# A change to a kernel

A Trainium2 kernel in raw Bass for eight cores. Each change is traced through the code before it is run; then its result is given, and at the end why.

## The inputs

From the reference program:

~~~python
kernel_name = 'mk_metaformer_d1_conv_nchw384_898b98'
~~~

The reference program's inputs, by name, type and shape, before any split over the cores:

~~~text
x: float32 [4, 384, 64, 64]
L0_conv_ln_w: float32 [96]
L0_conv_ln_b: float32 [96]
L0_conv_w_qkv: float32 [128, 96]
L0_conv_bn1_g: float32 [128]
L0_conv_bn1_b: float32 [128]
L0_conv_bn1_m: float32 [128]
L0_conv_bn1_v: float32 [128]
L0_conv_w_proj: float32 [384, 384]
L0_conv_bn2_g: float32 [384]
L0_conv_bn2_b: float32 [384]
L0_conv_bn2_m: float32 [384]
L0_conv_bn2_v: float32 [384]
L0_ffn_c_fc_1: float32 [1536, 32]
L0_ffn_c_fc_2: float32 [1, 12]
L0_ffn_c_proj_1: float32 [32, 1536]
L0_ffn_c_proj_2: float32 [12, 1]
~~~

## The kernel

This version passes the check below. Parts that the changes do not touch are left out, as marked.

~~~python
from contextlib import ExitStack
from itertools import chain
import numpy as np
import concourse.bass as bass
from concourse import mybir
F32, F16, BF16 = mybir.dt.float32, mybir.dt.float16, mybir.dt.bfloat16
ALU = mybir.AluOpType
ACT = mybir.ActivationFunctionType
AX = mybir.AxisListType
ds = bass.ds
B, C, H, W = 4, 384, 64, 64
N = H * W
CORES = 8
SHARES = CORES // B
OWN = N // SHARES
P = 128
PD, QK = 96, 16
QKV = 2 * QK + PD
KT = C // P
CH = 512
NCH = N // CH
NG = OWN // CH
TPC = CH // P
SKIP = C - PD
NT = N // P
DFF, DR, DB = 1536, 32, 12
JT = DFF // P
NSTK = 6 * QK
NROW = NSTK + 3
VP = 2 * PD + 2
VN = 2 * PD + 1
KPU = 2
NU = NT // KPU
UW = KPU * CH
RING = 4
LN_IN_EPS, LN_ATTN_EPS, LN_FFN_EPS, BN_EPS = 1e-6, 1e-5, 1e-5, 1e-5
F16_TOP = 2.0 ** 14
SKIP_SCALE = 2.0 ** 9
U_SCALE = 2.0 ** 9
W_TOP = 2.0 ** 12
TINY = 1e-30
SCALE = QK ** -0.5
EXP_SHIFT = 10 / SCALE
POOL_LOW = tuple(i for i in range(NU) if i not in (2, 7, 12))
DVE_HIGH = (2, 7)
DVE_LOW = tuple(i for i in range(NU) if i not in POOL_LOW)
ACT_HIGH = tuple(i for i in range(NU) if i not in DVE_HIGH)
NMX = TPC * NCH
LEAD = 3
SKIP_AT = (1, 3, 4, 7)
assert len(SKIP_AT) == NG
MAX_AT = [2, 0, 3, 3, 2, 2, 0, 3, 3, 3, 1, 0, 3, 3, 2, 2]
MAX_ROWS_AT = 11
FINISH_AT = (3, 5, 8, 13, 14)
LAST_FINISH_AT = (3, 5, 8, 10, 11)
assert len(FINISH_AT) == TPC + 1
MAX_EARLY = sum(MAX_AT[MAX_ROWS_AT:])
assert sum(MAX_AT) == NMX
N_QKV_LOADS, N_LOADS = 4, 14
TERMS = 3 * KT
PRODUCTS_AHEAD = (6, 6, 6, 0)
PRODUCTS_AT = [5] * 6 + [2] * 2 + [5, 5, 4, 3] + [2] * 6 + [3] * 6 + [3] * 3
assert sum(PRODUCTS_AHEAD) + sum(PRODUCTS_AT) == (NG - 1) * TPC * TERMS
DOWN_AFTER, Z_COPY_AFTER, Z_TURN_AFTER, LAST_TURN_AT = 6, 15, 19, (8, 10, 11)
EARLY_TURNS = {0: (0, 0, 5), 1: (0, 1, 4), 2: (0, 2, 5), 3: (1, 0, 4), 4: (1, 1, 5), 5: (1, 2, 4)}
EARLY_PRODUCTS, PRODUCTS_FROM = 6, 6
EARLY_OUT = (8, 9, 11, 12)
NORMALISE_AT, SPLIT_AT = 13, 15
WP_SCALED_AT, WP_HIGH_AT, WP_LOW_AT = (0, 4), (0, 8), (2, 13)
FC_HIGH_AT, FC_LOW_AT, FOLD_AT, SHIFT_AT = (1, 6), (2, 15), (3, 2), (3, 5)
MXC = NMX + 2
UP_BANKS = (0, 1, 2)
Z_BANK = 3
TILE_BANKS = (4, 5, 7)
TURN_BANK = 6
Z_AT = CH // 2
RESULTS_POOL = ((0, 1, 2, 3), (0, 1, 2, 3), (), (3,))
RESULTS_DVE = ((), (), (0, 1, 2, 3), (0, 1, 2))
LAST_STORES = (0, 3, 1, 2)
FIRST_MAX_BANKS = (4, 5, 6)
ROW_BANK, SET_UP_BANK = 3, 7
def first_max_bank(c, t):
    return FIRST_MAX_BANKS[(c * TPC + t) % len(FIRST_MAX_BANKS)]
def tile_bank(q, t):
    return TILE_BANKS[t % 2] if q == 0 else TILE_BANKS[((q - 1) * TPC + t) % len(TILE_BANKS)]
def u_bank(q):
    return Z_BANK if q == 0 else TURN_BANK
def max_tiles_at(i):
    first = sum(MAX_AT[MAX_ROWS_AT:i]) if i >= MAX_ROWS_AT else MAX_EARLY + sum(MAX_AT[:i])
    return range(first, first + MAX_AT[i])
def build(nc, A):
    ctx = ExitStack()
    with ctx:
        def sb(name, shape, dt=F32):
            return ctx.enter_context(nc.sbuf_tensor(name, shape, dt))
        def sem(name):
            return ctx.enter_context(nc.semaphore(name))
# ... lines 98 to 107 left out
        wp_raw = sb("wp_raw", [P, KT, C])
        fc_raw = sb("fc_raw", [P, DFF])
        fc1 = sb("fc1", [3 * DR, DFF], F16)
        p1t = sb("p1t", [P, JT, DR])
        p2_row = sb("p2_row", [P, C])
        sum_parts = sb("sum_parts", [P, DR])
        fold = sb("fold", [P, C])
        gelu_scale = sb("gelu_scale", [P, 1])
        binv_row = sb("binv_row", [P, C])
        shift_row = sb("shift_row", [P, C])
        tops = sb("tops", [P, 4])
        top = sb("top", [P, 8])
        col_scale = sb("col_scale", [P, KT])
        ks = sb("ks", [P, N], BF16)
        qs = sb("qs", [P, OWN], BF16)
        vs = sb("vs", [P, NT, VP], F16)
        xm_hi = sb("xm_hi", [P, NG * TPC, C], F16)
        xm_lo = sb("xm_lo", [P, NG * TPC, C], F16)
        xtok = sb("xtok", [P, NCH, TPC, C])
        wide = sb("wide", [P, N])
        xch = wide[0:PD, :]
        cent = wide[:, 0:TPC * C].rearrange("p (t c) -> p t c", t=TPC)
        xc = [half_kb.bitcast(F16).rearrange("p (k a n) -> p k a n", k=KT, a=2)
              for half_kb in (wide[:, TPC * C:2 * TPC * C], fc_raw[:, :])]
        zs = wide[:, 3072:3584]
        pool32 = sb("pool32", [P, 8192])
        p32 = pool32[:, 0:RING * UW].rearrange("p (r n) -> p r n", r=RING)
# ... lines 135 to 165 left out
        ztok = sb("ztok", [P, 2, TPC, DR])
# ... lines 167 to 180 left out
        ps = ctx.enter_context(nc.psum_tensor("ps", [P, 8, 512], F32))
        def bank16(b, dt):
            return ps[:, b, :].bitcast(dt)
# ... lines 184 to 189 left out
        tau_ready = sem("tau_ready")
        tops_ready = sem("tops_ready")
        row_copied = sem("row_copied")
        wp_scaled = sem("wp_scaled")
        wp_high = sem("wp_high")
        fc_high = sem("fc_high")
        shift_step = sem("shift_step")
        mean_scaled = sem("mean_scaled")
        wp_ready = sem("wp_ready")
        residual_ready = sem("residual_ready")
        set_up = sem("set_up")
        w_qkv_ready = sem("w_qkv_ready")
        qkv_loaded = sem("qkv_loaded")
        fc_ready = sem("fc_ready")
        x_arrived = [sem(f"x_arrived{j}") for j in range(NCH)]
        a_stat = sem("a_stat")
        a_eps = sem("a_eps")
        a_var = sem("a_var")
        a_rstd = sem("a_rstd")
# ... lines 209 to 217 left out
        skip_f = sem("skip_f")
# ... lines 219 to 238 left out
        x1_ready = sem("x1_ready")
# ... lines 240 to 242 left out
        centred = sem("centred")
        folded = sem("folded")
        c_rstd = sem("c_rstd")
        u_split = sem("u_split")
        ut_ready = sem("ut_ready")
        ut_copied = sem("ut_copied")
        h_ready = sem("h_ready")
        g_ready = sem("g_ready")
        z_ready = sem("z_ready")
        z_copied = sem("z_copied")
        down_done = sem("down_done")
        zt_ready = sem("zt_ready")
        zt_copied = sem("zt_copied")
        spread_dve = sem("spread_dve")
        spread_pool = sem("spread_pool")
        out_dve = sem("out_dve")
        out_pool = sem("out_pool")
        stored = sem("stored")
        xtok_v = A["xtok"].rearrange("(t p) c -> p t c", p=P)
        out_v = A["out"].rearrange("(t p) c -> p t c", p=P)
        block = ctx.enter_context(nc.Block())
        @block.sync
        def _(sp):
            sp.dma_start(raw_qkv[:, :], A["w_qkv"]).then_inc(qkv_loaded, 16)
            sp.dma_start(ln[:, :], A["ln"].partition_broadcast(P)).then_inc(qkv_loaded, 16)
            for j in range(NCH):
                if j == 1:
                    sp.wait_ge(qkv_loaded, 16 * N_QKV_LOADS)
                if j == 3:
                    sp.wait_ge(w_loaded, 16 * N_LOADS)
                sp.dma_start(xch[:, ds(j * CH, CH)], A["x"][:, ds(j * CH, CH)]).then_inc(x_arrived[j], 16)
                sp.dma_start(xtok[:, j, :, :], xtok_v[:, j * TPC:(j + 1) * TPC, :]).then_inc(x_arrived[j], 16)
            for q in range(NG - 1):
                if RESULTS_POOL[q]:
                    sp.wait_ge(out_pool, sum(len(r) for r in RESULTS_POOL[:q + 1]))
                if RESULTS_DVE[q]:
                    sp.wait_ge(out_dve, sum(len(r) for r in RESULTS_DVE[:q + 1]))
                sp.dma_start(out_v[:, q * TPC:(q + 1) * TPC, :], xtok[:, q, :, :]).then_inc(stored, 16)
            dve_before, pool_before = (sum(len(r) for r in of[:NG - 1]) for of in (RESULTS_DVE, RESULTS_POOL))
            for t in LAST_STORES:
                if t in RESULTS_POOL[-1]:
                    sp.wait_ge(out_pool, pool_before + RESULTS_POOL[-1].index(t) + 1)
                else:
                    sp.wait_ge(out_dve, dve_before + RESULTS_DVE[-1].index(t) + 1)
                sp.dma_start(out_v[:, (NG - 1) * TPC + t, :], xtok[:, NG - 1, t, :]).then_inc(stored, 16)
            sp.wait_ge(stored, 16 * (NG - 1 + TPC))
        @block.tensor
        def _(pe):
            mm = pe.matmul
            def set_up_qkv():
                pe.wait_ge(w1_ready, 1)
                pe.transpose(ps[0:PD, SET_UP_BANK, 0:P], w1, ident[:, :])
                mm(ps[:, ROW_BANK, 0:P], ones[:, :], diag[:, :], start=True, stop=True).then_inc(set_pe, 1)
            def set_up_scales():
                pe.wait_ge(tau_ready, 1)
                for k in range(KT):
                    mm(ps[:, ROW_BANK, k * P:(k + 1) * P], ones[:, :], diag_bn[:, k, :], start=True, stop=True)
                mm(ps[0:PD, SET_UP_BANK, 0:1], ident[:, 2 * QK:], sc[:, 3:4], start=True, stop=True)
                pe.transpose(ps[0:4, SET_UP_BANK, 8:8 + P], tops[:, :], ident[:, :]).then_inc(set_pe, 1)
            def set_up_tops():
                pe.wait_ge(tops_ready, 1)
                mm(ps[:, SET_UP_BANK, 256:260], ones[0:4, :], diag_top, start=True, stop=True).then_inc(set_pe, 1)
            def qkv_products(j):
                pe.wait_ge(x_arrived[j], 32)
                if j >= 2:
                    pe.wait_ge(qkv_scaled, j - 1)
                for t in range(TPC):
                    last = mm(ps[:, j % 2, t * QKV:(t + 1) * QKV], xch[:, j * CH + t * P:j * CH + (t + 1) * P], w_qkv[:, :],
                              start=True, stop=True)
                last.then_inc(qkv_ready, 1)
# ... lines 313 to 325 left out
            def max_tile(gq, g, idx):
                t, c = divmod(idx, NCH)
                pe.wait_ge(mx_free, gq * MXC + idx + 1)
                mm(ps[:, 4 + idx % 2, :], qs[0:NSTK, ds(g * CH + t * P, P)], ks[0:NSTK, c * CH:(c + 1) * CH],
                   start=True, stop=True).then_inc(mx_ready, 1)
            def first_max_chunk(c):
                pe.wait_ge(stk_copied, c + 1)
                for t in range(TPC):
                    n = c * TPC + t
                    pe.wait_ge(mx_free, n + 3 - len(FIRST_MAX_BANKS))
                    mm(ps[:, first_max_bank(c, t), :], qs[0:NSTK, t * P:(t + 1) * P], ks[0:NSTK, ds(c * CH, CH)],
                       start=True, stop=True).then_inc(mx_ready, 1)
            def max_rows(gq):
                pe.wait_ge(mx_free, gq * MXC + NMX + 1)
                pe.wait_ge(nm_step, (gq + 1) * 6)
                for t in range(TPC):
                    last = pe.transpose(bank16(4, BF16)[0:3, t * P:(t + 1) * P], nms[:, t, :], ident_b[:, :])
                last.then_inc(mx_ready, 1)
# ... lines 344 to 353 left out
            def values(gq, i, between=None):
                if i in POOL_LOW:
                    pe.wait_ge(low_pool, (gq + 1) * len(POOL_LOW) + (POOL_LOW.index(i) + 1))
                else:
                    pe.wait_ge(low_dve, (gq + 1) * len(DVE_LOW) + (DVE_LOW.index(i) + 1))
                if i == 0 and gq >= 1:
                    pe.wait_ge(acs_ready, gq * 2)
# ... lines 361 to 378 left out
                    def next_max():
                        if tiles and i < MAX_ROWS_AT and left >= 1:
                            max_tile(gq + 1, g + 1, tiles.pop(0))
                        if tiles and i > MAX_ROWS_AT and left >= 2:
                            max_tile(gq + 2, g + 2, tiles.pop(0))
# ... lines 384 to 414 left out
            def project(q):
                terms = [(part, k, w) for k in range(KT) for part, w in ((0, wp_hi), (0, wp_lo), (1, wp_hi))]
                for t in range(TPC):
                    bk = ps[:, tile_bank(q, t), 0:C]
                    for n, (part, k, w) in enumerate(terms):
                        if n == 0:
# ... lines 421 to 427 left out
                            elif q == 0 or q == 1 and t < 2:
                                pe.wait_ge(x1_ready, q * TPC + t - 1)
                            else:
                                pe.wait_ge(x1_ready, q * TPC + t + 1 - len(TILE_BANKS))
                        last = mm(bk, xc[q % 2][:, k, part, t * P:(t + 1) * P], w[:, k, :], start=(n == 0), stop=(n == TERMS - 1))
                        if n == TERMS - 1:
                            last.then_inc(y_ready, 1)
                        yield
            def turn_u(q):
                pe.wait_ge(u_split, (q + 1) * 4)
                if q >= 1:
                    pe.wait_ge(xt_copied, NG * KT)
                for t in range(TPC):
                    last = pe.transpose(bank16(u_bank(q), F16)[0:3 * DR, t * P:(t + 1) * P], us[:, q % 2, t, :], ident_h[:, :])
                last.then_inc(ut_ready, 1)
            def up(q, j):
                n = q * JT + j
                if j == 0:
                    pe.wait_ge(ut_copied, q + 1)
                    pe.wait_ge(wp_ready, 2)
                if n < len(UP_BANKS):
                    pe.wait_ge(xt_copied, 2 * KT + n + 1)
                pe.wait_ge(g_ready, n + 1)
                mm(ps[:, UP_BANKS[n % len(UP_BANKS)], :], fc1[:, j * P:(j + 1) * P], uc[:, q % 2, :], start=True, stop=True
                   ).then_inc(h_ready, 1)
            def down(q, r):
                pe.wait_ge(g_ready, q * JT + 4 * r + 4 + len(UP_BANKS))
                if r == 0 and q >= 1:
                    pe.wait_ge(z_copied, q)
                for c in range(4):
                    last = mm(ps[c * DR:(c + 1) * DR, Z_BANK, :], p1t[:, 4 * r + c, :], gel[:, 4 * r + c, :],
                              start=(r == 0), stop=(r == JT // 4 - 1), tile_position=(0, c * DR))
                last.then_inc(down_done, 1)
            def turn_z(q):
                pe.wait_ge(z_copied, q + 1)
                if q >= 1:
                    pe.wait_ge(zt_copied, q)
                for t in range(TPC):
                    last = mm(ps[:, TURN_BANK, Z_AT + t * DR:Z_AT + (t + 1) * DR], zs[:, t * P:(t + 1) * P], sum_parts[:, :],
                              start=True, stop=True)
                last.then_inc(zt_ready, 1)
            def phase_c():
                products = chain(*(project(q) for q in range(1, NG)))
                for n in range(NG * JT + Z_TURN_AFTER - JT + 1):
                    q, j = divmod(n, JT)
                    if j == 0 and q < NG:
                        turn_u(q)
                        for _ in range(PRODUCTS_AHEAD[q]):
                            next(products)
                    if q < NG:
                        up(q, j)
                    if n in LAST_TURN_AT:
                        turn_input(NG - 1, LAST_TURN_AT.index(n), TURN_BANK)
                    if n < len(PRODUCTS_AT):
                        for _ in range(PRODUCTS_AT[n]):
                            next(products)
                    done, step = divmod(n - DOWN_AFTER, 4)
                    if step == 0 and 0 <= done < NG * JT // 4:
                        down(*divmod(done, JT // 4))
                    if n >= Z_TURN_AFTER and (n - Z_TURN_AFTER) % JT == 0:
                        turn_z((n - Z_TURN_AFTER) // JT)
            def phase_b():
                pe.wait_ge(v_lo, NCH)
                max_rows(0)
                for i in range(LEAD):
                    scores(0, 0, i)
                    for idx in range(MAX_EARLY * i // LEAD, MAX_EARLY * (i + 1) // LEAD):
                        max_tile(1, 1, idx)
                for g in range(NG):
                    group(g, g, min(2, NG - 1 - g))
# ... lines 498 to 513 left out
        def _(act):
# ... lines 515 to 548 left out
            def skip_values(j):
# ... lines 550 to 553 left out
                for t in range(TPC):
                    last = act.activation(skip[:, s, t, :], xtok[:, j, t, PD:C], ACT.Relu,
                                          bias=skip_b[:, s, t:t + 1], scale=skip_s[:, s, t:t + 1])
                last.then_inc(skip_f, 1)
                act.wait_ge(skip_f, j + 1)
                act.activation(xm_hi[:, ds(j * TPC, TPC), PD:C], skip[:, s, :, :], ACT.Copy).then_inc(skip_hi, 1)
            def stack_k(j):
                s = j % 2
                act.wait_ge(qk_split, 3 * (j + 1))
                if j >= 2:
                    act.wait_ge(stk_turned, j - 1)
                for lo, n in ((0, 3), (3, 2), (5, 1)):
                    last = act.activation(stk[:, s, :, lo * QK:(lo + n) * QK].rearrange("p t (l c) -> p t l c", l=n),
                                          parts[:, s, :, 0:n, QK:2 * QK], ACT.Copy)
                last.then_inc(k_stacked, 1)
            def copy_stacks(j):
                act.wait_ge(stk_turned, j + 1)
                src = bank16(2, BF16)
                last = act.activation(ks[0:NROW, ds(j * CH, CH)], src[0:NROW, 0:CH], ACT.Copy)
                if j < NG:
                    last = act.activation(qs[0:NSTK, ds(j * CH, CH)], src[0:NSTK, CH:2 * CH], ACT.Copy)
                last.then_inc(stk_copied, 1)
            def exponentials(gq, i):
# ... lines 577 to 584 left out
                if j in POOL_LOW:
                    act.wait_ge(low_pool, (gq + (1 if i >= RING else 0)) * len(POOL_LOW) + (POOL_LOW.index(j) + 1))
                else:
                    act.wait_ge(low_dve, (gq + (1 if i >= RING else 0)) * len(DVE_LOW) + (DVE_LOW.index(j) + 1))
                act.activation(p32[:, i % RING, :].rearrange("p (h n) -> p h n", h=KPU), scores, ACT.Exp,
                               scale=SCALE).then_inc(exp_done, 1)
            def group(g):
                for i in range(NU):
                    exponentials(g, i)
                    if (g, i) == WP_HIGH_AT:
                        act.wait_ge(wp_scaled, 1)
                        act.activation(wp_hi[:, :, :], wp_raw[:, :, :], ACT.Copy, scale=top[:, 5:6]).then_inc(wp_high, 1)
                    if (g, i) == FC_HIGH_AT:
                        act.activation(fc1[:, :], fc_raw[0:3 * DR, :], ACT.Copy, scale=top[0:3 * DR, 7:8]).then_inc(fc_high, 1)
            def gelu(q, j):
                n = q * JT + j
                act.wait_ge(h_ready, n + 1)
                if q >= 1 and j % 4 == 0:
                    act.wait_ge(down_done, (q - 1) * (JT // 4) + j // 4 + 1)
                act.activation(gel[:, j, :], ps[:, UP_BANKS[n % len(UP_BANKS)], :], ACT.Gelu, scale=gelu_scale[:, 0:1]).then_inc(g_ready, 1)
            def copy_z(q):
                act.wait_ge(down_done, (q + 1) * (JT // 4))
                if q >= 1:
                    act.wait_ge(zt_ready, q)
                act.activation(zs[:, :], ps[:, Z_BANK, :], ACT.Copy).then_inc(z_copied, 1)
            def copy_turned(q, k, bank):
                act.wait_ge(xt_ready, q * KT + k + 1)
                act.activation(xc[q % 2][:, k, :, :].rearrange("p a n -> p (a n)"), bank16(bank, F16),
                               ACT.Copy).then_inc(xt_copied, 1)
            def phase_c():
                for k in range(KT):
                    copy_turned(2, k, UP_BANKS[k])
                for n in range(NG * JT + Z_COPY_AFTER - JT + 1):
                    q, j = divmod(n, JT)
                    if q < NG:
                        gelu(q, j)
                    if n in LAST_TURN_AT:
                        copy_turned(NG - 1, LAST_TURN_AT.index(n), TURN_BANK)
                    if n >= Z_COPY_AFTER and (n - Z_COPY_AFTER) % JT == 0:
                        copy_z((n - Z_COPY_AFTER) // JT)
            def copy_row():
                act.wait_ge(set_pe, 2)
                act.activation(binv_row[:, :], ps[:, ROW_BANK, 0:C], ACT.Copy).then_inc(row_copied, 1)
            act.wait_ge(set_dve, 1)
            act.activation(table[:, :], ones[:, 0:1], ACT.Exp)
# ... lines 630 to 647 left out
        def _(v):
# ... lines 649 to 652 left out
            def link(ins):
                steps[0] += 1
                ins.then_inc(set_dve, 1)
                v.wait_ge(set_dve, steps[0])
            def set_up_identities():
                link(v.tensor_copy(ident_h[:, :], ident[:, :]))
                link(v.tensor_copy(ident_b[:, :], ident[:, :]))
# ... lines 660 to 711 left out
            def set_up_tops():
                link(v.memset(col_scale[:, :], 1.0 / SKIP_SCALE))
                v.wait_ge(set_pe, 2)
                link(v.tensor_copy(col_scale[0:PD, 0:1], ps[0:PD, SET_UP_BANK, 0:1]))
                link(v.tensor_reduce(sc[0:4, 13:14], ps[0:4, SET_UP_BANK, 8:8 + P], AX.X, ALU.max))
                link(v.tensor_scalar(diag_top, ident[0:4, 0:4], sc[0:4, 13:14], None, ALU.mult))
                v.sem_inc(tops_ready, 1)
            def set_up_bounds():
                v.wait_ge(set_pe, 3)
                link(v.tensor_copy(top[:, 0:4], ps[:, SET_UP_BANK, 256:260]))
                link(v.tensor_scalar(top[:, 4:5], top[:, 0:1], top[:, 2:3], top[:, 3:4], ALU.mult, ALU.mult))
                v.tensor_scalar(top[:, 4:5], top[:, 4:5], TINY, 1.0 / W_TOP, ALU.max, ALU.mult)
                link(v.tensor_scalar(top[:, 6:7], top[:, 1:2], TINY, 1.0 / F16_TOP, ALU.max, ALU.mult))
                v.reciprocal(top[:, 5:6], top[:, 4:5])
                link(v.reciprocal(top[:, 7:8], top[:, 6:7]))
                v.sem_inc(set_up, 1)
            def late_set_up(at):
                if at == WP_SCALED_AT:
# ... lines 730 to 732 left out
                    last.then_inc(wp_scaled, 1)
                if at == WP_LOW_AT:
                    v.wait_ge(wp_high, 1)
                    v.scalar_tensor_tensor(wp_lo[:, :, :], wp_raw[:, :, :], top[:, 5:6], wp_hi[:, :, :],
                                           ALU.mult, ALU.subtract).then_inc(wp_ready, 1)
                if at == FC_LOW_AT:
                    v.wait_ge(fc_high, 1)
                    v.scalar_tensor_tensor(fc1[DR:2 * DR, :], fc_raw[DR:2 * DR, :], top[DR:2 * DR, 7:8], fc1[DR:2 * DR, :],
                                           ALU.mult, ALU.subtract).then_inc(wp_ready, 1)
                if at == FOLD_AT:
                    link(v.tensor_reduce(sc[:, 7:8], fold[:, :], AX.X, ALU.max, apply_absolute_value=True))
                    link(v.tensor_scalar(sc[:, 8:9], sc[:, 7:8], TINY, 1.0 / U_SCALE, ALU.max, ALU.mult))
                    link(v.reciprocal(sc[:, 9:10], sc[:, 8:9]))
                    link(v.tensor_scalar(fold[:, :], fold[:, :], sc[:, 9:10], None, ALU.mult))
                    v.tensor_tensor(gelu_scale[:, :], top[:, 6:7], sc[:, 8:9], ALU.mult).then_inc(wp_ready, 1)
                if at == SHIFT_AT:
                    v.wait_ge(shift_step, 1)
                    v.wait_ge(skip_f, 1)
                    v.tensor_tensor(xtok[:, 0, :, :], xtok[:, 0, :, :],
                                    shift_row[:, :].unsqueeze(1).to_broadcast([P, TPC, C]), ALU.add).then_inc(residual_ready, 1)
            def sums(j):
                s = j % 2
                v.wait_ge(x_arrived[j], 32)
                if j >= 2:
                    v.wait_ge(a_stat, (j - 1) * 2)
                for t in range(TPC):
                    v.bn_stats(bst[:, s, t, 0, :], xtok[:, j, t, 0:PD])
                    last = v.bn_stats(bst[:, s, t, 1, :], xtok[:, j, t, PD:C])
                last.then_inc(a_stat, 1)
            def moments(j):
                s = j % 2
                v.wait_ge(a_stat, j * 2 + 1)
                v.sem_inc(passed, 1)
                for t in range(TPC):
                    v.bn_aggr(mv[:, j, t, 0, :], bst[:, s, t, :, :].rearrange("p a n -> p (a n)"))
                    last = v.bn_aggr(mv[:, j, t, 1, :], bst[:, s, t, 0, :])
                last.then_inc(a_stat, 1)
            def input_variance(j):
                v.wait_ge(a_stat, j * 2 + 2)
                if j >= 2:
                    v.wait_ge(a_rstd, j - 1)
                v.tensor_scalar(var[:, j % 2, 0, :], mv[:, j, :, 0, 1], LN_IN_EPS, None, ALU.add).then_inc(a_eps, 1)
            def attention_variance(j):
                v.wait_ge(a_eps, j + 1)
                v.scalar_tensor_tensor(var[:, j % 2, 1, :], var[:, j % 2, 0, :], LN_ATTN_EPS, mv[:, j, :, 1, 1],
                                       ALU.mult, ALU.add).then_inc(a_var, 1)
            def bias_qk(j):
                s = j % 2
# ... lines 781 to 786 left out
                v.tensor_tensor(qkf[:, s, :, :], qkvf[:, s, :, 0:2 * QK],
                                bias_qkv[:, 0:2 * QK].unsqueeze(1).to_broadcast([P, TPC, 2 * QK]),
                                ALU.add).then_inc(qk_biased, 1)
                v.wait_ge(qk_biased, 2 * j + 1)
                v.tensor_copy(parts[:, s, :, 0, :], qkf[:, s, :, :]).then_inc(qk_biased, 1)
            def skip_scales(j):
                s = j % 2
                if j >= 2:
                    v.wait_ge(skip_f, j - 1)
                v.tensor_scalar(skip_s[:, s, :], rstd[:, j, 0, :], SKIP_SCALE, None, ALU.mult).then_inc(a_skip, 1)
                v.wait_ge(a_skip, j * 2 + 1)
                v.scalar_tensor_tensor(skip_b[:, s, :], mv[:, j, :, 0, 0], -1.0, skip_s[:, s, :],
                                       ALU.mult, ALU.mult).then_inc(a_skip, 1)
            def stack_q(j):
                s = j % 2
                v.wait_ge(qk_split, 3 * (j + 1))
                if j >= 2:
                    v.wait_ge(stk_turned, j - 1)
                for part, (lo, n) in enumerate(((0, 3), (3, 2), (5, 1))):
                    last = v.tensor_copy(stk[:, s, :, P + lo * QK:P + (lo + n) * QK].rearrange("p t (l c) -> p t l c", l=n),
                                         parts[:, s, :, part:part + 1, 0:QK].to_broadcast([P, TPC, n, QK]))
                last.then_inc(q_stacked, 1)
            def max_tile(gq, idx):
                t, c = divmod(idx, NCH)
                v.wait_ge(mx_ready, gq * (NMX + 1) + idx + 1)
                v.tensor_reduce(mxp[:, t, c:c + 1], ps[:, 4 + idx % 2, :], AX.X, ALU.max).then_inc(mx_free, 1)
            def first_max(c, t):
                v.wait_ge(mx_ready, c * TPC + t + 1)
                v.tensor_reduce(mxp[:, t, c:c + 1], ps[:, first_max_bank(c, t), :], AX.X, ALU.max).then_inc(mx_free, 1)
            def max_parts(gq):
                v.wait_ge(mx_free, gq * MXC + NMX + 2)
                v.tensor_reduce(nmr[:, :], mxp[:, :, :], AX.X, ALU.max, negate=True).then_inc(nm_step, 1)
                v.wait_ge(nm_step, gq * 6 + 1)
                v.tensor_scalar(nm[:, :], nmr[:, :], EXP_SHIFT, None, ALU.add).then_inc(nm_step, 1)
                v.wait_ge(nm_step, gq * 6 + 2)
                v.tensor_copy(nms[:, :, 0], nm[:, :]).then_inc(nm_step, 1)
                v.wait_ge(nm_step, gq * 6 + 3)
                v.tensor_tensor(nmr[:, :], nm[:, :], nms[:, :, 0], ALU.subtract).then_inc(nm_step, 1)
                v.wait_ge(nm_step, gq * 6 + 4)
                v.tensor_copy(nms[:, :, 1], nmr[:, :]).then_inc(nm_step, 1)
                v.wait_ge(nm_step, gq * 6 + 5)
                v.tensor_tensor(nms[:, :, 2], nmr[:, :], nms[:, :, 1], ALU.subtract).then_inc(nm_step, 1)
            def max_rows(gq, g):
                v.wait_ge(mx_ready, (gq + 1) * (NMX + 1))
                v.tensor_copy(qs[NSTK:NROW, ds(g * CH, CH)], bank16(4, BF16)[0:3, 0:CH]).then_inc(mx_free, 2)
            def high_low(gq, i):
# ... lines 833 to 837 left out
                if i in DVE_LOW:
                    if i in DVE_HIGH:
                        v.wait_ge(high_dve, gq * len(DVE_HIGH) + (DVE_HIGH.index(i) + 1))
                    else:
                        v.wait_ge(high_act, gq * len(ACT_HIGH) + (ACT_HIGH.index(i) + 1))
                        v.wait_ge(exp_done, n + 3)
                    v.tensor_tensor(p_lo[:, i % RING, :], p32[:, i % RING, :], p_hi[:, i % RING, :],
                                    ALU.subtract).then_inc(low_dve, 1)
            def take_accumulators(gq):
                v.wait_ge(pv_done, (gq + 1) * NU + RING)
                for h in range(2):
                    v.tensor_copy(acs[:, 2 * h:2 * h + 2, 0:VN],
                                  ps[:, 6 + h, 0:2 * VP].rearrange("p (t n) -> p t n", t=2)[:, :, 0:VN]
                                  ).then_inc(acs_ready, 1)
            def finish_group(gq, g, step):
                at = ds(g * TPC, TPC)
                if step == 0:
                    v.wait_ge(acs_ready, (gq + 1) * 2)
                    v.reciprocal(rsum[:, :], acs[:, :, PD]).then_inc(post, 1)
                    v.tensor_tensor(attn[:, :, :], acs[:, :, 0:PD], acs[:, :, PD + 1:VN], ALU.add).then_inc(post, 1)
                if step == 1:
                    v.wait_ge(post, gq * 6 + 2)
                    v.tensor_tensor(attn[:, :, :], attn[:, :, :],
                                    rsum[:, :].unsqueeze(2).to_broadcast([P, TPC, PD]), ALU.mult).then_inc(post, 1)
                if step == 2:
                    v.wait_ge(post, gq * 6 + 3)
                    v.tensor_tensor(attn[:, :, :], attn[:, :, :],
                                    bias_qkv[:, 2 * QK:].unsqueeze(1).to_broadcast([P, TPC, PD]), ALU.add).then_inc(post, 1)
                if step == 3:
                    v.wait_ge(post, gq * 6 + 4)
                    v.tensor_scalar(xm_hi[:, at, 0:PD], attn[:, :, :], 0.0, None, ALU.max).then_inc(post, 1)
                if step == 4:
                    v.wait_ge(post, gq * 6 + 5)
                    v.scalar_tensor_tensor(xm_lo[:, at, 0:PD], attn[:, :, :], 0.0, xm_hi[:, at, 0:PD],
                                           ALU.max, ALU.subtract).then_inc(post, 1)
            def group(gq, g, first, left):
                for i in range(NU):
# ... lines 875 to 895 left out
                    if left == 0 and i in EARLY_OUT:
                        residual(0, EARLY_OUT.index(i))
                    if left == 0 and i == NORMALISE_AT:
                        normalise(0)
                    if left == 0 and i == SPLIT_AT:
                        split_u(0)
            def copy_turned(q, k, bank):
                v.wait_ge(xt_ready, q * KT + k + 1)
                v.tensor_copy(xc[q % 2][:, k, :, :].rearrange("p a n -> p (a n)"),
                              bank16(bank, F16)).then_inc(xt_copied, 1)
            def residual(q, t):
                if t == 0:
                    v.wait_ge(residual_ready, q + 1)
                v.wait_ge(y_ready, q * TPC + t + 1)
                v.scalar_tensor_tensor(xtok[:, q, t, :], ps[:, tile_bank(q, t), 0:C], top[:, 4:5],
                                       xtok[:, q, t, :], ALU.mult, ALU.add).then_inc(x1_ready, 1)
                if t >= 1:
                    tile_moments(q, t - 1)
                v.wait_ge(x1_ready, q * TPC + t + 1)
                v.bn_stats(cst[:, q % 2, t, :], xtok[:, q, t, :]).then_inc(c_stat, 1)
                if t >= 1:
                    fold_tile(q, t - 1)
            def tile_moments(q, t):
                v.wait_ge(c_stat, q * TPC + t + 1)
                v.sem_inc(passed, 1)
                v.bn_aggr(cmv[:, q % 2, t, :], cst[:, q % 2, t, :]).then_inc(c_moments, 1)
            def fold_tile(q, t):
                v.wait_ge(c_moments, q * TPC + t + 1)
                v.scalar_tensor_tensor(cent[:, t, :], xtok[:, q, t, :], cmv[:, q % 2, t, 0:1], fold[:, :],
                                       ALU.subtract, ALU.mult).then_inc(centred, 1)
                v.wait_ge(centred, q * TPC + t + 1)
                v.tensor_reduce(ur[:, t, :], cent[:, t, :].rearrange("p (a b) -> p a b", b=DB), AX.X,
                                ALU.add).then_inc(folded, 1)
            def normalise(q):
                tile_moments(q, TPC - 1)
                v.wait_ge(c_moments, (q + 1) * TPC)
                v.tensor_scalar(cvar[:, q % 2, :], cmv[:, q % 2, :, 1], LN_FFN_EPS, None, ALU.add).then_inc(c_var, 1)
                fold_tile(q, TPC - 1)
            def split_u(q):
                s = q % 2
                v.wait_ge(c_rstd, q + 1)
                v.wait_ge(folded, (q + 1) * TPC)
                v.tensor_tensor(uf[:, s, :, :], ur[:, :, :],
                                crstd[:, s, :].unsqueeze(2).to_broadcast([P, TPC, DR]), ALU.mult).then_inc(u_split, 1)
                v.wait_ge(u_split, q * 4 + 1)
                v.tensor_copy(us[:, s, :, 0:DR], uf[:, s, :, :]).then_inc(u_split, 1)
                v.tensor_copy(us[:, s, :, DR:2 * DR], uf[:, s, :, :]).then_inc(u_split, 1)
                v.wait_ge(u_split, q * 4 + 2)
                v.tensor_tensor(us[:, s, :, 2 * DR:3 * DR], uf[:, s, :, :], us[:, s, :, 0:DR],
                                ALU.subtract).then_inc(u_split, 1)
            def copy_u(q):
                v.wait_ge(ut_ready, q + 1)
                v.tensor_copy(uc[:, q % 2, :], bank16(u_bank(q), F16)[0:3 * DR, 0:CH]).then_inc(ut_copied, 1)
            def copy_zt(q):
                v.wait_ge(zt_ready, q + 1)
                if q >= 2:
                    v.wait_ge(out_pool, sum(len(r) for r in RESULTS_POOL[:q - 1]))
                v.tensor_copy(ztok[:, q % 2, :, :].rearrange("p t a -> p (t a)"),
                              ps[:, TURN_BANK, Z_AT:Z_AT + TPC * DR]).then_inc(zt_copied, 1)
            def results(q):
                before = sum(len(r) for r in RESULTS_DVE[:q])
                v.wait_ge(zt_copied, q + 1)
                v.wait_ge(folded, NG * TPC)
                if before:
                    v.wait_ge(out_dve, before)
                tiles = RESULTS_DVE[q]
                for n in range(len(tiles) + 1):
                    if n < len(tiles):
                        v.tensor_tensor(cent[:, tiles[n], :].rearrange("p (a b) -> p a b", b=DB),
                                        p2_row[:, :].rearrange("p (a b) -> p a b", b=DB),
                                        ztok[:, q % 2, tiles[n], :].unsqueeze(2).to_broadcast([P, DR, DB]),
                                        ALU.mult).then_inc(spread_dve, 1)
                    if 1 <= n:
                        t = tiles[n - 1]
                        v.wait_ge(spread_dve, before + n)
                        v.tensor_tensor(xtok[:, q, t, :], cent[:, t, :], xtok[:, q, t, :], ALU.add).then_inc(out_dve, 1)
            def phase_c():
                copy_u(0)
                take_accumulators(NG - 1)
                for step in range(TPC + 1):
                    finish_group(NG - 1, NG - 1, step)
                for q in range(1, NG):
                    for t in range(TPC):
                        residual(q, t)
                        if t == 0 and q >= 2:
                            copy_u(q - 1)
                    normalise(q)
                    if q >= 2:
                        copy_zt(q - 2)
                    split_u(q)
                copy_u(NG - 1)
                for q in range(NG - 2, NG):
                    copy_zt(q)
                    results(q)
            def phase_b():
                max_parts(0)
                max_rows(0, 0)
                for idx in range(MAX_EARLY):
                    max_tile(1, idx)
                high_low(0, 0)
                for g in range(NG):
                    group(g, g, g == 0, min(2, NG - 1 - g))
# ... lines 998 to 1036 left out
        def _(g):
            g.sem_inc(low_pool, len(POOL_LOW))
            def root(out, of, powers):
                return g.tensor_tensor(out, of, powers, ALU.pow)
            def rstd_a(j):
                g.wait_ge(a_var, j + 1)
                root(rstd[:, j, :, :].rearrange("p a t -> p (a t)"), var[:, j % 2, :, :].rearrange("p a t -> p (a t)"),
                     expo[:, :]).then_inc(a_rstd, 1)
            def split_qk(j):
                s = j % 2
                g.wait_ge(qk_biased, 2 * (j + 1))
                g.tensor_tensor(rest[:, s, :, :], qkf[:, s, :, :], parts[:, s, :, 0, :], ALU.subtract).then_inc(qk_split, 1)
                g.wait_ge(qk_split, 3 * j + 1)
                g.tensor_copy(parts[:, s, :, 1, :], rest[:, s, :, :]).then_inc(qk_split, 1)
                g.wait_ge(qk_split, 3 * j + 2)
                g.tensor_tensor(parts[:, s, :, 2, :], rest[:, s, :, :], parts[:, s, :, 1, :], ALU.subtract).then_inc(qk_split, 1)
            def low_v(j):
                tiles = ds(j * TPC, TPC)
                g.wait_ge(v_hi, j + 1)
                g.tensor_tensor(vs[:, tiles, PD + 1:VN], qkvf[:, j % 2, :, 2 * QK:], vs[:, tiles, 0:PD],
                                ALU.subtract).then_inc(v_lo, 1)
            def low_skip(j):
                tiles = ds(j * TPC, TPC)
                g.wait_ge(skip_hi, j + 1)
                g.tensor_tensor(xm_lo[:, tiles, PD:C], skip[:, j % 2, :, :], xm_hi[:, tiles, PD:C],
                                ALU.subtract).then_inc(skip_lo, 1)
            def shift_residual(q):
                g.wait_ge(shift_step, 1)
                g.wait_ge(skip_f, q + 1)
                g.tensor_tensor(xtok[:, q, :, :], xtok[:, q, :, :],
                                shift_row[:, :].unsqueeze(1).to_broadcast([P, TPC, C]), ALU.add).then_inc(residual_ready, 1)
            def results(q):
                before = sum(len(r) for r in RESULTS_POOL[:q])
                g.wait_ge(zt_copied, q + 1)
                if before:
                    g.wait_ge(out_pool, before)
                for t in RESULTS_POOL[q]:
                    g.tensor_tensor(spread[:, t, :].rearrange("p (a b) -> p a b", b=DB), p2_row[:, :].rearrange("p (a b) -> p a b", b=DB),
                                    ztok[:, q % 2, t, :].unsqueeze(2).to_broadcast([P, DR, DB]), ALU.mult).then_inc(spread_pool, 1)
                for n, t in enumerate(RESULTS_POOL[q]):
                    g.wait_ge(spread_pool, before + n + 1)
                    g.tensor_tensor(xtok[:, q, t, :], spread[:, t, :], xtok[:, q, t, :], ALU.add).then_inc(out_pool, 1)
            def rstd_c(q, s):
                g.wait_ge(c_var, q + 1)
                g.tensor_tensor(crstd[:, s, :], cvar[:, s, :], expo[:, 0:TPC], ALU.pow).then_inc(c_rstd, 1)
            def low_parts(gq):
                for i in POOL_LOW:
                    if i in DVE_HIGH:
                        g.wait_ge(high_dve, gq * len(DVE_HIGH) + (DVE_HIGH.index(i) + 1))
                    else:
                        g.wait_ge(high_act, gq * len(ACT_HIGH) + (ACT_HIGH.index(i) + 1))
                    g.wait_ge(exp_done, gq * NU + i + 3)
                    g.tensor_tensor(p_lo[:, i % RING, :], p32[:, i % RING, :], p_hi[:, i % RING, :],
                                    ALU.subtract).then_inc(low_pool, 1)
# ... lines 1091 to 1094 left out
            for j in range(NCH):
# ... lines 1096 to 1105 left out
                if j - 1 in SKIP_AT:
                    low_skip(SKIP_AT.index(j - 1))
                if j == 0:
                    g.wait_ge(bn_var_ready, 2)
                    root(binv[:, 1:4], bvar[:, 1:4], expo[:, 0:3]).then_inc(set_pool, 1)
                if j == 3:
                    g.wait_ge(row_copied, 1)
                    g.tensor_tensor(bn_mean, bn_mean, binv_row[:, :], ALU.mult).then_inc(mean_scaled, 1)
                    g.wait_ge(mean_scaled, 1)
                    g.tensor_tensor(shift_row[:, :], shift_row[:, :], bn_mean, ALU.subtract).then_inc(shift_step, 1)
            for q in range(NG):
                if SKIP_AT[q] == NCH - 1:
                    low_skip(q)
            for gq in range(NG):
                low_parts(gq)
            rstd_c(0, 0)
            for q in range(1, NG):
                shift_residual(q)
            rstd_c(1, 1)
            rstd_c(2, 0)
            results(0)
            rstd_c(3, 1)
            results(1)
            results(3)
_WEIGHTS = {"L0_conv_ln_w": "ln_w", "L0_conv_ln_b": "ln_b", "L0_conv_w_qkv": "w_qkv",
            "L0_conv_bn1_g": "bn1_g", "L0_conv_bn1_b": "bn1_b", "L0_conv_bn1_m": "bn1_m", "L0_conv_bn1_v": "bn1_v",
            "L0_conv_w_proj": "w_proj", "L0_conv_bn2_g": "bn2_g", "L0_conv_bn2_b": "bn2_b", "L0_conv_bn2_m": "bn2_m",
            "L0_conv_bn2_v": "bn2_v", "L0_ffn_c_fc_1": "c_fc_1", "L0_ffn_c_fc_2": "c_fc_2",
            "L0_ffn_c_proj_1": "c_proj_1", "L0_ffn_c_proj_2": "c_proj_2"}
def shape_constants():
    return {"ident": np.eye(P, dtype=np.float32), "sum_parts": np.tile(np.eye(DR, dtype=np.float32), (P // DR, 1))}
def kernel(**inputs):
    import concourse.bacc as bacc
# ... lines 1139 to 1156 left out
    aps = {key[3:]: nc.dram_tensor(key, a.shape, mybir.dt.from_np(a.dtype), kind="ExternalInput").ap()
           for key, a in in_maps[0].items()}
    aps["out"] = nc.dram_tensor("out_0", (OWN, C), F32, kind="ExternalOutput").ap()
# ... lines 1160 to 1167 left out
~~~

## The check

Each version is built for the chip and then run in the instruction-level simulator with its race detector on. The run must end, and the outputs must be finite and agree with the reference within bounds. A version can fail by a data race, a semaphore race, a deadlock, NaN or inf, wrong values, a read of memory that it has not written, or a refusal by the build. The simulator fills memory that was never written with NaN and refuses most reads of bytes that still belong to an earlier tile.

## Change 1, to the kernel above

~~~diff
--- before.py
+++ after.py
@@ -67,22 +67,22 @@
 EARLY_OUT = (8, 9, 11, 12)
 NORMALISE_AT, SPLIT_AT = 13, 15
 WP_SCALED_AT, WP_HIGH_AT, WP_LOW_AT = (0, 4), (0, 8), (2, 13)
-FC_HIGH_AT, FC_LOW_AT, FOLD_AT, SHIFT_AT = (1, 6), (2, 15), (3, 2), (3, 5)
+FC_HIGH_AT, FC_LOW_AT, FOLD_AT = (1, 6), (2, 15), (3, 2)
 MXC = NMX + 2
 UP_BANKS = (0, 1, 2)
 Z_BANK = 3
 TILE_BANKS = (4, 5, 7)
 TURN_BANK = 6
 Z_AT = CH // 2
-RESULTS_POOL = ((0, 1, 2, 3), (0, 1, 2, 3), (), (3,))
-RESULTS_DVE = ((), (), (0, 1, 2, 3), (0, 1, 2))
-LAST_STORES = (0, 3, 1, 2)
+RESULTS_POOL = 2
 FIRST_MAX_BANKS = (4, 5, 6)
 ROW_BANK, SET_UP_BANK = 3, 7
 def first_max_bank(c, t):
     return FIRST_MAX_BANKS[(c * TPC + t) % len(FIRST_MAX_BANKS)]
 def tile_bank(q, t):
     return TILE_BANKS[t % 2] if q == 0 else TILE_BANKS[((q - 1) * TPC + t) % len(TILE_BANKS)]
+def result_bank(q, t):
+    return TILE_BANKS[((NG - 1 + q - RESULTS_POOL) * TPC + t) % len(TILE_BANKS)]
 def u_bank(q):
     return Z_BANK if q == 0 else TURN_BANK
 def max_tiles_at(i):
@@ -114,6 +114,7 @@
         fold = sb("fold", [P, C])
         gelu_scale = sb("gelu_scale", [P, 1])
         binv_row = sb("binv_row", [P, C])
+        p2_parts = binv_row
         shift_row = sb("shift_row", [P, C])
         tops = sb("tops", [P, 4])
         top = sb("top", [P, 8])
@@ -196,7 +197,8 @@
         shift_step = sem("shift_step")
         mean_scaled = sem("mean_scaled")
         wp_ready = sem("wp_ready")
-        residual_ready = sem("residual_ready")
+        shift_added = sem("shift_added")
+        p2_ready = sem("p2_ready")
         set_up = sem("set_up")
         w_qkv_ready = sem("w_qkv_ready")
         qkv_loaded = sem("qkv_loaded")
@@ -253,7 +255,7 @@
         down_done = sem("down_done")
         zt_ready = sem("zt_ready")
         zt_copied = sem("zt_copied")
-        spread_dve = sem("spread_dve")
+        result_ready = sem("result_ready")
         spread_pool = sem("spread_pool")
         out_dve = sem("out_dve")
         out_pool = sem("out_pool")
@@ -273,17 +275,13 @@
                 sp.dma_start(xch[:, ds(j * CH, CH)], A["x"][:, ds(j * CH, CH)]).then_inc(x_arrived[j], 16)
                 sp.dma_start(xtok[:, j, :, :], xtok_v[:, j * TPC:(j + 1) * TPC, :]).then_inc(x_arrived[j], 16)
             for q in range(NG - 1):
-                if RESULTS_POOL[q]:
-                    sp.wait_ge(out_pool, sum(len(r) for r in RESULTS_POOL[:q + 1]))
-                if RESULTS_DVE[q]:
-                    sp.wait_ge(out_dve, sum(len(r) for r in RESULTS_DVE[:q + 1]))
+                if q < RESULTS_POOL:
+                    sp.wait_ge(out_pool, (q + 1) * TPC)
+                else:
+                    sp.wait_ge(out_dve, (q + 1 - RESULTS_POOL) * TPC)
                 sp.dma_start(out_v[:, q * TPC:(q + 1) * TPC, :], xtok[:, q, :, :]).then_inc(stored, 16)
-            dve_before, pool_before = (sum(len(r) for r in of[:NG - 1]) for of in (RESULTS_DVE, RESULTS_POOL))
-            for t in LAST_STORES:
-                if t in RESULTS_POOL[-1]:
-                    sp.wait_ge(out_pool, pool_before + RESULTS_POOL[-1].index(t) + 1)
-                else:
-                    sp.wait_ge(out_dve, dve_before + RESULTS_DVE[-1].index(t) + 1)
+            for t in range(TPC):
+                sp.wait_ge(out_dve, (NG - 1 - RESULTS_POOL) * TPC + t + 1)
                 sp.dma_start(out_v[:, (NG - 1) * TPC + t, :], xtok[:, NG - 1, t, :]).then_inc(stored, 16)
             sp.wait_ge(stored, 16 * (NG - 1 + TPC))
         @block.tensor
@@ -460,6 +458,18 @@
                 last.then_inc(down_done, 1)
             def turn_z(q):
                 pe.wait_ge(z_copied, q + 1)
+                if q >= RESULTS_POOL:
+                    if q == RESULTS_POOL:
+                        pe.wait_ge(p2_ready, 1)
+                    for t in range(TPC):
+                        n = NG * TPC + (q - RESULTS_POOL) * TPC + t
+                        if n - len(TILE_BANKS) < NG * TPC:
+                            pe.wait_ge(x1_ready, n + 1 - len(TILE_BANKS))
+                        else:
+                            pe.wait_ge(out_dve, n + 1 - len(TILE_BANKS) - NG * TPC)
+                        last = mm(ps[:, result_bank(q, t), 0:C], zs[:, t * P:(t + 1) * P], p2_parts[:, :], start=True, stop=True)
+                        last.then_inc(result_ready, 1)
+                    return
                 if q >= 1:
                     pe.wait_ge(zt_copied, q)
                 for t in range(TPC):
@@ -604,8 +614,10 @@
                 act.activation(gel[:, j, :], ps[:, UP_BANKS[n % len(UP_BANKS)], :], ACT.Gelu, scale=gelu_scale[:, 0:1]).then_inc(g_ready, 1)
             def copy_z(q):
                 act.wait_ge(down_done, (q + 1) * (JT // 4))
-                if q >= 1:
+                if 1 <= q <= RESULTS_POOL:
                     act.wait_ge(zt_ready, q)
+                if q > RESULTS_POOL:
+                    act.wait_ge(result_ready, (q - RESULTS_POOL) * TPC)
                 act.activation(zs[:, :], ps[:, Z_BANK, :], ACT.Copy).then_inc(z_copied, 1)
             def copy_turned(q, k, bank):
                 act.wait_ge(xt_ready, q * KT + k + 1)
@@ -745,11 +757,9 @@
                     link(v.reciprocal(sc[:, 9:10], sc[:, 8:9]))
                     link(v.tensor_scalar(fold[:, :], fold[:, :], sc[:, 9:10], None, ALU.mult))
                     v.tensor_tensor(gelu_scale[:, :], top[:, 6:7], sc[:, 8:9], ALU.mult).then_inc(wp_ready, 1)
-                if at == SHIFT_AT:
-                    v.wait_ge(shift_step, 1)
-                    v.wait_ge(skip_f, 1)
-                    v.tensor_tensor(xtok[:, 0, :, :], xtok[:, 0, :, :],
-                                    shift_row[:, :].unsqueeze(1).to_broadcast([P, TPC, C]), ALU.add).then_inc(residual_ready, 1)
+                    v.tensor_tensor(p2_parts[:, :].rearrange("p (a b) -> p a b", b=DB),
+                                    p2_row[:, :].rearrange("p (a b) -> p a b", b=DB),
+                                    sum_parts[:, :].unsqueeze(2).to_broadcast([P, DR, DB]), ALU.mult).then_inc(p2_ready, 1)
             def sums(j):
                 s = j % 2
                 v.wait_ge(x_arrived[j], 32)
@@ -905,7 +915,7 @@
                               bank16(bank, F16)).then_inc(xt_copied, 1)
             def residual(q, t):
                 if t == 0:
-                    v.wait_ge(residual_ready, q + 1)
+                    v.wait_ge(shift_added, 16 * (q + 1))
                 v.wait_ge(y_ready, q * TPC + t + 1)
                 v.scalar_tensor_tensor(xtok[:, q, t, :], ps[:, tile_bank(q, t), 0:C], top[:, 4:5],
                                        xtok[:, q, t, :], ALU.mult, ALU.add).then_inc(x1_ready, 1)
@@ -948,27 +958,13 @@
                 v.tensor_copy(uc[:, q % 2, :], bank16(u_bank(q), F16)[0:3 * DR, 0:CH]).then_inc(ut_copied, 1)
             def copy_zt(q):
                 v.wait_ge(zt_ready, q + 1)
-                if q >= 2:
-                    v.wait_ge(out_pool, sum(len(r) for r in RESULTS_POOL[:q - 1]))
                 v.tensor_copy(ztok[:, q % 2, :, :].rearrange("p t a -> p (t a)"),
                               ps[:, TURN_BANK, Z_AT:Z_AT + TPC * DR]).then_inc(zt_copied, 1)
             def results(q):
-                before = sum(len(r) for r in RESULTS_DVE[:q])
-                v.wait_ge(zt_copied, q + 1)
-                v.wait_ge(folded, NG * TPC)
-                if before:
-                    v.wait_ge(out_dve, before)
-                tiles = RESULTS_DVE[q]
-                for n in range(len(tiles) + 1):
-                    if n < len(tiles):
-                        v.tensor_tensor(cent[:, tiles[n], :].rearrange("p (a b) -> p a b", b=DB),
-                                        p2_row[:, :].rearrange("p (a b) -> p a b", b=DB),
-                                        ztok[:, q % 2, tiles[n], :].unsqueeze(2).to_broadcast([P, DR, DB]),
-                                        ALU.mult).then_inc(spread_dve, 1)
-                    if 1 <= n:
-                        t = tiles[n - 1]
-                        v.wait_ge(spread_dve, before + n)
-                        v.tensor_tensor(xtok[:, q, t, :], cent[:, t, :], xtok[:, q, t, :], ALU.add).then_inc(out_dve, 1)
+                for t in range(TPC):
+                    v.wait_ge(result_ready, (q - RESULTS_POOL) * TPC + t + 1)
+                    v.tensor_tensor(xtok[:, q, t, :], ps[:, result_bank(q, t), 0:C], xtok[:, q, t, :],
+                                    ALU.add).then_inc(out_dve, 1)
             def phase_c():
                 copy_u(0)
                 take_accumulators(NG - 1)
@@ -984,8 +980,7 @@
                         copy_zt(q - 2)
                     split_u(q)
                 copy_u(NG - 1)
-                for q in range(NG - 2, NG):
-                    copy_zt(q)
+                for q in range(RESULTS_POOL, NG):
                     results(q)
             def phase_b():
                 max_parts(0)
@@ -1063,18 +1058,17 @@
             def shift_residual(q):
                 g.wait_ge(shift_step, 1)
                 g.wait_ge(skip_f, q + 1)
-                g.tensor_tensor(xtok[:, q, :, :], xtok[:, q, :, :],
-                                shift_row[:, :].unsqueeze(1).to_broadcast([P, TPC, C]), ALU.add).then_inc(residual_ready, 1)
+                g.dma_start(xtok[:, q, :, :], shift_row[:, :].unsqueeze(1).to_broadcast([P, TPC, C]),
+                            accum_op=ALU.add).then_inc(shift_added, 16)
             def results(q):
-                before = sum(len(r) for r in RESULTS_POOL[:q])
                 g.wait_ge(zt_copied, q + 1)
-                if before:
-                    g.wait_ge(out_pool, before)
-                for t in RESULTS_POOL[q]:
+                if q >= 1:
+                    g.wait_ge(out_pool, q * TPC)
+                for t in range(TPC):
                     g.tensor_tensor(spread[:, t, :].rearrange("p (a b) -> p a b", b=DB), p2_row[:, :].rearrange("p (a b) -> p a b", b=DB),
-                                    ztok[:, q % 2, t, :].unsqueeze(2).to_broadcast([P, DR, DB]), ALU.mult).then_inc(spread_pool, 1)
-                for n, t in enumerate(RESULTS_POOL[q]):
-                    g.wait_ge(spread_pool, before + n + 1)
+                                    ztok[:, q, t, :].unsqueeze(2).to_broadcast([P, DR, DB]), ALU.mult).then_inc(spread_pool, 1)
+                for t in range(TPC):
+                    g.wait_ge(spread_pool, q * TPC + t + 1)
                     g.tensor_tensor(xtok[:, q, t, :], spread[:, t, :], xtok[:, q, t, :], ALU.add).then_inc(out_pool, 1)
             def rstd_c(q, s):
                 g.wait_ge(c_var, q + 1)
@@ -1113,20 +1107,21 @@
                     g.tensor_tensor(bn_mean, bn_mean, binv_row[:, :], ALU.mult).then_inc(mean_scaled, 1)
                     g.wait_ge(mean_scaled, 1)
                     g.tensor_tensor(shift_row[:, :], shift_row[:, :], bn_mean, ALU.subtract).then_inc(shift_step, 1)
+                if j == 5:
+                    for q in range(NG - 1):
+                        shift_residual(q)
             for q in range(NG):
                 if SKIP_AT[q] == NCH - 1:
                     low_skip(q)
+            shift_residual(NG - 1)
             for gq in range(NG):
                 low_parts(gq)
             rstd_c(0, 0)
-            for q in range(1, NG):
-                shift_residual(q)
             rstd_c(1, 1)
             rstd_c(2, 0)
             results(0)
             rstd_c(3, 1)
             results(1)
-            results(3)
 _WEIGHTS = {"L0_conv_ln_w": "ln_w", "L0_conv_ln_b": "ln_b", "L0_conv_w_qkv": "w_qkv",
             "L0_conv_bn1_g": "bn1_g", "L0_conv_bn1_b": "bn1_b", "L0_conv_bn1_m": "bn1_m", "L0_conv_bn1_v": "bn1_v",
             "L0_conv_w_proj": "w_proj", "L0_conv_bn2_g": "bn2_g", "L0_conv_bn2_b": "bn2_b", "L0_conv_bn2_m": "bn2_m",
~~~

### Trace

1. Hunks in order.
- Constants: `SHIFT_AT` goes, `RESULTS_POOL` becomes the integer 2, `RESULTS_DVE` and `LAST_STORES` go, and `result_bank` is added over banks 4, 5, 7.
- `p2_parts = binv_row` is an alias, [128, 384] fp32.
- Semaphores: `residual_ready` is replaced by `shift_added`; `p2_ready` and `result_ready` are added; `spread_dve` goes.
- SP: new store waits on `out_pool` and `out_dve`.
- PE `turn_z`: for q >= 2, four matmuls into the result banks.
- ACT `copy_z`: a new wait for q = 3.
- DVE: the shift of group 0 leaves, the `p2_parts` product is added, `residual` waits on `shift_added`, `copy_zt` loses a wait, and `results` reads PSUM.
- Pool: `shift_residual` becomes an accumulating DMA, issued at j == 5 and after the loop; `results` runs for q = 0, 1 only.

2. Result banks. `result_bank(2, t)` has index (3+2-2)*4+t = 12..15, and `result_bank(3, t)` 16..19, all modulo 3. The projections of q = 1..3 have indices 0..11, so the rotation continues. Could a matmul write a bank before its last reader has finished?
- q=2, t=0: n = 16, index 12. The bank's earlier user is index 9, tile q=3, t=1. `x1_ready >= 14` is that tile's count.
- t=1 needs 15 and t=2 needs 16.
- t=3: n = 19 and 19-3 = 16 is not below 16, so `out_dve >= 1`: index 12 has been read.
- q=3: t=0 is index 16, whose predecessor index 13 is the second DVE result; `out_dve >= 20+1-3-16 = 2`. t=3 needs 5, which is index 16.

Each wait names the right reader.

3. Operands. `zs[:, t*128:...]` is [128, 128] fp32 and `p2_parts` is [128, 384] fp32. The output is 1536 bytes, inside a 2 KiB bank. `results` takes one tensor from PSUM and one from SBUF, which VectorE allows. Arithmetic: `p2_parts[p, 12a+b] = p2_row[12a+b] * sum_parts[p, a]`, and `sum_parts` is an identity tiled four times. The product therefore sums the four 32-row parts of z and scales by p2, as the old two-stage path did.

4. Who owns the bytes of `p2_parts`? ACT writes `binv_row` in `copy_row`, and Pool reads it at j == 3, then executes `g.wait_ge(mean_scaled, 1)`. Pool's later `low_pool` increments gate ACT's exponentials, whose `exp_done` reaches DVE before (3, 2). The DVE write is thus after the Pool read. PE reads after `p2_ready >= 1`. Any use in the part of `late_set_up` left out at `WP_SCALED_AT` cannot be seen, though (0, 4) precedes (3, 2).

5. `zs` reuse. `copy_z(2)` waits `zt_ready >= 2`, so `turn_z(1)` has read it. `copy_z(3)` waits `result_ready >= (3-2)*4 = 4`, all four matmuls of `turn_z(2)`. PE waits `z_copied >= 3` and `>= 4`. Ordered both ways.

6. Could the new waits deadlock? `turn_z` runs at n = 19, 31, 43, 55. At n = 43 PE needs `x1_ready` up to 16, then `out_dve >= 1`. DVE reaches `results(2)` after `copy_u(3)`, which needs the `turn_u(3)` of n = 36, and then waits only for `result_ready >= 1`. `copy_z(3)` on ACT is at n = 51. Pool's `results(1)` follows `rstd_c(3, 1)`, so DVE's `split_u(3)` is not blocked. There is no cycle.

7. SP. q = 0 and 1 wait `out_pool >= 4, 8`; q = 2 waits `out_dve >= 4`; the last tiles wait 5, 6, 7, 8. `stored` ends at 16*7. `copy_zt` now runs for q = 0 and 1 only, one slot of `ztok` each, so its removed `out_pool` wait guarded a reuse that no longer occurs. The removed `folded` wait guarded `cent`, which `results` no longer writes; `fold_tile`'s `centred` wait already covers its reads of `xtok`.

8. Shift, readiness. At j == 5, q = 0..2 need `skip_f >= 1, 2, 3`. `low_skip(2)` stands earlier in that trip, because `SKIP_AT[2] = 4`, and its `skip_hi >= 3` follows `skip_f` 3. `shift_residual(3)` follows `low_skip(3)`. ACT has read `xtok` by then, and DVE's sums precede the `rstd` that the skip needs. `shift_row` was finished behind `shift_step`. An accumulating DMA from the GpSimd queue is legal, and a repeating source is too.

9. Shift, completion. The line is `accum_op=ALU.add).then_inc(shift_added, 16)`, executed for q = 0, 1, 2 in one loop. Between issues Pool waits only on `shift_step` and `skip_f`, neither of which a shift DMA raises. Three DMAs are in flight on one semaphore, and the fourth is issued later, also with no wait on `shift_added`. The reader is `v.wait_ge(shift_added, 16 * (q + 1))`. For q = 0 the threshold is 16. Which increments meet it?

The Trainium skill's DMA page says that two DMAs in flight sharing one semaphore let a wait for 16·(k+1) pass before DMA k has landed, since the engines of DMA k+1 fill the count, and calls for one semaphore per in-flight slot. So 16 can be made of increments from DMAs 0 to 3 in any mix. For q = 1 and 2 it is the same with 32 and 48. Only q = 3, at 64, needs all of them.

10. Does anything else order them? `residual(0, 0)` runs in group 3, far later in time, at `EARLY_OUT` step 8. But Pool's `low_pool` increments come from compute instructions, and issuing a DMA before them says nothing of its completion. No other instruction waits on `shift_added`. Sharing the GpSimd queue does not help, because the same page says later descriptors may complete before earlier writes. The other printed DMA semaphores are waited on only at their full total: `x_arrived[j]` at 32, `qkv_loaded` at 16*4, `w_loaded` at 16*14, `stored` at its sum. This is the first partial wait on a shared one.

11. Weighing. Result banks, `zs`, the alias and the stores all close. The open fault is the partial wait on `shift_added`. Elapsed time makes the values right in a timed run, so wrong numbers are unlikely, but the wait can be met by different increments, and a checker of orderings should meet that at `residual(0, 0)` at the latest. The read of `xtok` behind it is unordered for the same reason, which ranks a data race second. What remains uncertain is whether the detector takes DMAs of one GpSimd queue as completing in order; if it does, the version should pass. The forecast is a semaphore race.

Verdict before the run: it fails with a semaphore race (chance of passing: 40 in 100).

### Result

The version failed with a semaphore race.

~~~text
SemaphoreRace: DVE (I-3739) waits for semaphore $115 shift_added >= 16, which can be met by Pool (I-4090) (incremented it to 16) and also by Pool (I-4117) (incremented it to 64): on hardware the wait may pass after either.
~~~

## Trying a fix

Step 9 found this fault. DVE I-3739 is `v.wait_ge(shift_added, 16 * (q + 1))` at q = 0. The counts 16 and 64 belong to Pool I-4090 and I-4117, the first and fourth shift DMA. Each group needs its own semaphore, awaited at its full 16.

~~~diff
--- before.py
+++ after.py
@@ -198,5 +198,5 @@
         mean_scaled = sem("mean_scaled")
         wp_ready = sem("wp_ready")
-        shift_added = sem("shift_added")
+        shift_added = [sem(f"shift_added{q}") for q in range(NG)]
         p2_ready = sem("p2_ready")
         set_up = sem("set_up")
@@ -916,5 +916,5 @@
             def residual(q, t):
                 if t == 0:
-                    v.wait_ge(shift_added, 16 * (q + 1))
+                    v.wait_ge(shift_added[q], 16)
                 v.wait_ge(y_ready, q * TPC + t + 1)
                 v.scalar_tensor_tensor(xtok[:, q, t, :], ps[:, tile_bank(q, t), 0:C], top[:, 4:5],
@@ -1060,5 +1060,5 @@
                 g.wait_ge(skip_f, q + 1)
                 g.dma_start(xtok[:, q, :, :], shift_row[:, :].unsqueeze(1).to_broadcast([P, TPC, C]),
-                            accum_op=ALU.add).then_inc(shift_added, 16)
+                            accum_op=ALU.add).then_inc(shift_added[q], 16)
             def results(q):
                 g.wait_ge(zt_copied, q + 1)
~~~

Each semaphore now receives one DMA's 16 increments, so the wait for 16 covers exactly the DMA that writes `xtok[:, q, :, :]`. The DMAs touch disjoint groups and only read `shift_row`, so they stay in flight together. Three more semaphores are needed, and $115 leaves likely room below 256. The remaining risk is a second fault behind the first, in the result banks or in left-out uses of `binv_row`; the traced orderings make that the smaller chance. Chance of passing: 88 in 100.

The patched version passed the check.

The run confirms that separate semaphores close the race and that no second fault stood behind it in this check; the patched version was not run on a chip. The patch cures the fault: each 16 belongs to one DMA. It adds no wait, keeps the four DMAs free to overlap, and costs three more semaphores. Separate semaphores are not the only cure, though: a wait for the full 64 before `residual(0, 0)` would by the same rule be safe too, at the price of waiting for all four groups; that was not run. The forecast's room below 256 rested on unseen allocations; the build accepted them.

## Why change 1 failed

The deciding rule is the Trainium skill's, from its DMA page: a partial wait on a semaphore shared by DMAs in flight can pass before the intended one lands.

The original kernel also counted with one semaphore, but compute instructions raised it. DVE made the first increment, and Pool's came after `rstd_c(0, 0)`, whose `c_var` wait follows `residual(0, 0)`.

On a chip the order is equally missing, so a stale read or lost update is possible, though the read comes much later; not run.

The trace in hindsight. Step 9 decided it, and the counts of steps 2, 6 and 7 recompute: `x1_ready` 14, 15, 16, then `out_dve` 1, 2 and 5 for the tiles named; `turn_z` at 19, 31, 43, 55; `stored` at 16*7.

Step 11's doubt is settled: the detector does not take DMAs of one GpSimd queue as completing in order. Its remark that elapsed time keeps values right is a guess, not run. Step 4 leaves part of `late_set_up` unseen, and step 8 leans on `skip_values`, partly left out; the patched version passed with both unchanged. The data race ranked second has the same cause, and the patched version, with a semaphore per group, does not have it.

To carry over. When a compute instruction that raised a counted semaphore becomes a DMA, check every wait below the total. It is safe if each increment that it does not count is ordered after the wait, or after the increments that it counts. DMAs in flight together give no such order, even on one queue: give each its own semaphore, or wait for the full total.
